# A change to a kernel

A Trainium2 kernel in raw Bass. Each change is traced through the code before it is run; then its result is given, and at the end why.

## The inputs

The reference program's inputs, by name, type and shape:

~~~text
L0_attn_a_x: float32 [1, 2048, 128]
L0_attn_a_Wq: float32 [128, 128]
L0_attn_a_Wk: float32 [128, 128]
L0_attn_a_Wv: float32 [128, 128]
L0_attn_b_Wq: float32 [128, 128]
L0_attn_b_bq: float32 [128]
L0_attn_b_Wk: float32 [128, 128]
L0_attn_b_bk: float32 [128]
L0_attn_b_Wv: float32 [128, 128]
L0_attn_b_bv: float32 [128]
L0_attn_b_Wp: float32 [128, 128]
L0_attn_b_bp: float32 [128]
L0_ffn_Wr: float32 [128, 8]
L0_ffn_br: float32 [8]
L0_ffn_W1: float32 [8, 128, 512]
L0_ffn_b1: float32 [8, 512]
L0_ffn_W2: float32 [8, 512, 128]
L0_ffn_b2: float32 [8, 128]
L1_attn_a_in_proj_w: float32 [512, 128]
L1_attn_a_conv_w: float32 [256, 1, 4]
L1_attn_a_conv_b: float32 [256]
L1_attn_a_x_proj_w: float32 [64, 256]
L1_attn_a_dt_proj_w: float32 [256, 64]
L1_attn_a_dt_proj_b: float32 [256]
L1_attn_a_A_log: float32 [256]
L1_attn_a_D: float32 [256]
L1_attn_a_out_proj_w: float32 [128, 256]
L1_attn_b_W_DQ: float32 [128, 32]
L1_attn_b_b_DQ: float32 [32]
L1_attn_b_W_UQ: float32 [32, 1024]
L1_attn_b_b_UQ: float32 [1024]
L1_attn_b_W_DKV: float32 [128, 32]
L1_attn_b_b_DKV: float32 [32]
L1_attn_b_W_UK: float32 [32, 1024]
L1_attn_b_b_UK: float32 [1024]
L1_attn_b_W_UV: float32 [32, 1024]
L1_attn_b_b_UV: float32 [1024]
L1_attn_b_W_QR: float32 [32, 256]
L1_attn_b_b_QR: float32 [256]
L1_attn_b_W_KR: float32 [128, 32]
L1_attn_b_b_KR: float32 [32]
L1_attn_b_W_O: float32 [1024, 128]
L1_attn_b_b_O: float32 [128]
L1_ffn_kernel: float32 [128, 128]
L1_ffn_bias: float32 [128]
L1_ffn_a: float32 [128, 16]
L1_ffn_b: float32 [16, 128]
L2_attn_a_W_in: float32 [128, 512]
L2_attn_a_conv_w: float32 [256, 1, 3]
L2_attn_a_conv_b: float32 [256]
L2_attn_a_W_B: float32 [256, 16]
L2_attn_a_W_C: float32 [256, 16]
L2_attn_a_A: float32 [16]
L2_attn_a_D: float32 [256]
L2_attn_a_W_out: float32 [256, 128]
L2_attn_b_wq: float32 [16, 128, 8]
L2_attn_b_bq: float32 [16, 1, 8]
L2_attn_b_wk: float32 [16, 128, 8]
L2_attn_b_bk: float32 [16, 1, 8]
L2_attn_b_wv: float32 [16, 128, 8]
L2_attn_b_bv: float32 [16, 1, 8]
L2_attn_b_wo: float32 [128, 128]
L2_attn_b_bo: float32 [128]
L2_ffn_wi: float32 [512, 128]
L2_ffn_bi: float32 [512]
L2_ffn_wo: float32 [128, 512]
L2_ffn_bo: float32 [128]
L2_ffn_lora_A: float32 [8, 16, 128]
L2_ffn_lora_B: float32 [8, 512, 16]
L2_ffn_gate_w: float32 [8, 128]
L2_ffn_gate_b: float32 [8]
L3_attn_a_Wq: float32 [128, 128]
L3_attn_a_Wk: float32 [128, 128]
L3_attn_a_Wv: float32 [128, 128]
L3_attn_a_Wkl: float32 [128, 128]
L3_attn_a_Wvl: float32 [128, 128]
L3_attn_a_haar_Wk: float32 [4, 8, 8]
L3_attn_a_haar_Wv: float32 [4, 8, 8]
L3_attn_a_haar_scale: float32 [4]
L3_attn_a_Wg: float32 [128, 256]
L3_attn_a_bg: float32 [128]
L3_attn_a_Wgo: float32 [1, 128]
L3_attn_a_bgo: float32 [1]
L3_attn_a_Wo: float32 [128, 128]
L3_attn_a_bo: float32 [128]
L3_attn_b_w_qkv: float32 [128, 384]
L3_attn_b_w_out: float32 [128, 128]
L3_attn_b_b_out: float32 [128]
L3_attn_b_mask_logits: float32 [5]
L3_ffn_gate_w: float32 [128, 8]
L3_ffn_gate_b: float32 [8]
L3_ffn_w1: float32 [8, 128, 512]
L3_ffn_b1: float32 [8, 512]
L3_ffn_w2: float32 [8, 512, 128]
L3_ffn_b2: float32 [8, 128]
~~~

## The kernel

This version passes the check below. Parts that the changes do not touch are left out, as marked.

~~~python
from contextlib import ExitStack
import numpy as np
import concourse.bass as bass
from concourse import mybir
F32 = mybir.dt.float32
BF16 = mybir.dt.bfloat16
ACT = mybir.ActivationFunctionType
ALU = mybir.AluOpType
AX = mybir.AxisListType
P = 128
T = 2048
D = 128
NT = T // P
CW = 512
NC = T // CW
# ... lines 16 to 23 left out
    def __init__(self, eng, sem, base=0, at=0):
        self.eng, self.sem, self.base, self.n = eng, sem, base, at
# ... lines 26 to 37 left out
    def sem(self, name):
        return self.nc.alloc_semaphore(f"{self.name}_{name}")
# ... lines 40 to 49 left out
def residual_and_norm(g, pairs=None, bias=None, routed=False, first=False, jobs=(), jobs_ready=None, tables_in=None, heads=None, router=None, tokens=None):
    last = g.last
    nc, X, yT, nT, ident = g.nc, g.X, g.yT, g.nT, g.ident
    HALF = CW // 2
    with Stage(g, "norm") as st:
# ... lines 55 to 61 left out
        XB = 2 if tokens is None else NC
# ... lines 63 to 76 left out
        ring = [head[0], head[1], back[0], back[1]]
# ... lines 78 to 108 left out
        def first_part(act, n):
# ... lines 110 to 112 left out
            else:
                act.wait_ge(summed, n + 1)
                b = steps[n][1].bias
                act.activation(part(0, n), ring[n % 4][:], ACT.Identity, bias=0.0 if b is None else b).then_inc(first_done, 1)
        def less_first(dve, n):
            dve.wait_ge(first_done, n + 1)
            rest = of(heads.rest, n)
            if heads.turned is not None:
                dve.tensor_tensor(rest, rest, part(0, n), ALU.subtract).then_inc(first_less, 1)
# ... lines 122 to 131 left out
        def less_second(dve, n):
            dve.wait_ge(second_done, n + 1)
            rest = of(heads.rest, n)
            dve.tensor_tensor(rest, rest, part(1, n), ALU.subtract).then_inc(second_less, 1)
# ... lines 136 to 139 left out
        with nc.Block() as block:
# ... lines 141 to 210 left out
            def _(dve):
# ... lines 212 to 236 left out
                def normalize(c):
# ... lines 238 to 243 left out
                    for i in mine(c):
                        dve.tensor_scalar(xn[:, c % XB, tile(i % TPC)], X[:, tile(i)], moments[:, i, 0:1], rstd[:, i:i + 1],
                                          ALU.subtract, ALU.mult).then_inc(xn_ready, 1)
# ... lines 247 to 495 left out
E_N = 8
# ... lines 497 to 514 left out
def probabilities(ch, dve, v, m1, tot, act_in, act_out):
# ... lines 516 to 518 left out
    dve.tensor_tensor(v[:], v[:], wide(m1), ALU.subtract).then_inc(act_in, 1)
# ... lines 520 to 576 left out
def load_results(g, eng, k, n):
    at = result_rows(n)
    rows_y = (g.yT, g.y2)[k]
    eng.dma_start(rows_y[:, at].rearrange("p (i d) -> p i d", d=D),
                  g.scratch["results"][k * T + at.start:k * T + at.stop, :].rearrange("(i p) d -> p i d", p=P)).then_inc(g.y_in[n], 16)
# ... lines 582 to 584 left out
def routed_experts(g, probability, name, b2):
    nc, W, v, X = g.nc, g.W, g.logits, g.X
    tokens, results = g.scratch["tokens"], g.scratch["results"]
    S, PICKS = SLOT_TILES, 2 * NT
    QUARTERS, PARTS = 4, 3
    PQ = PICKS // QUARTERS
    WB, XB, YB, AHEAD = 3, 10, 12, 8
# ... lines 592 to 595 left out
    with Stage(g, "routed") as st:
# ... lines 597 to 609 left out
        upto, first = st.sb("upto", [P, E_N, NT]), st.sb("first", [P, E_N, NT])
# ... lines 611 to 616 left out
        place = st.sb("place", [P, 2, PICKS])
# ... lines 618 to 623 left out
        empty, source = st.sb("empty", [P, S]), st.sb("source", [P, S], U32)
# ... lines 625 to 653 left out
        with nc.Block() as block:
# ... lines 655 to 663 left out
            def _(pool):
                def gather(s):
# ... lines 666 to 669 left out
                    pool.indirect_dma_start(x[s % XB][:], None, tokens, bass.IndirectOffsetOnAxis(ap=source[:, s:s + 1], axis=0)).then_inc(x_in[s % XB], 16)
# ... lines 671 to 804 left out
            def _(dve):
# ... lines 806 to 810 left out
                if not probability:
                    dve.tensor_tensor(e2[:], m2[:], m1[:], ALU.subtract).then_inc(act_in, 1)
# ... lines 813 to 827 left out
                dve.tensor_tensor(in_tile[:], W["slot_tiles"].unsqueeze(1).to_broadcast([P, PICKS, S]),
                                  place[:, 0, :].unsqueeze(2).to_broadcast([P, PICKS, S]), ALU.is_equal).then_inc(in_tile_ready, 1)
                for q in range(QUARTERS):
# ... lines 831 to 834 left out
                    dve.tensor_tensor(lane[:, n, :], W["lanes"].unsqueeze(1).to_broadcast([P, PQ, P]),
                                      place[:, 1, n].unsqueeze(2).to_broadcast([P, PQ, P]), ALU.is_equal).then_inc(lane_ready, 1)
# ... lines 837 to 843 left out
                dve.tensor_scalar(source[:], goal[:], T - 1, None, ALU.bitwise_and).then_inc(source_ready, 1)
# ... lines 845 to 899 left out
HIGH = P // 2
# ... lines 901 to 905 left out
def exp_steps(causal):
    if causal:
        which = [[(j, c, c) for c in range(NC)] for j in range(4)]
        which += [[(4 + i, 1, 1), (4 + i, 2, 2), (4 + i, 3, 3), (12 + i, 3, 4)] for i in range(4)]
        which += [[(8 + i, 2, 2), (8 + i, 3, 3), (9 + i, 2, 5), (9 + i, 3, 4)] for i in (0, 2)]
    else:
        which = [[(j, c, c) for c in range(NC)] for j in range(NT)]
# ... lines 913 to 915 left out
        for j, c, place in tiles:
# ... lines 917 to 922 left out
def max_units(causal):
# ... lines 924 to 929 left out
    units = []
    while len(units) < 24:
        if len(units) in SINGLES:
# ... lines 933 to 939 left out
class HeadRows:
# ... lines 941 to 945 left out
        self.k_parts = st.sb("k_parts", [P, 3, T], BF16)
# ... lines 947 to 970 left out
    def direct_keys(self, eng, h):
        for a in range(3):
            eng.dma_start(self.ks[h][3 * DH * a:3 * DH * (a + 1), :], self.k_parts[h * DH:(h + 1) * DH]).then_inc(self.rows_in[h], 16)
    def store_part(self, g, eng, a, at, done):
        heads = slice(at.start // DH, at.stop // DH)
        eng.dma_start(by_head(g.scratch["q_parts"])[heads, a * DH:(a + 1) * DH, :], self.q[a][at, :]).then_inc(done, 16)
        eng.dma_start(g.scratch["k_parts"][a, at, :], self.k[a][at, :]).then_inc(done, 16)
    def store(self, g, eng):
        for a in range(3):
            eng.dma_start(g.scratch["q_parts"][a], self.q[a][:]).then_inc(self.stored, 16)
            eng.dma_start(g.scratch["k_parts"][a], self.k[a][:]).then_inc(self.stored, 16)
        for a, t in enumerate(self.twice):
            eng.dma_start(g.scratch["q_parts"][3 + a], t[:]).then_inc(self.stored, 16)
def load_queries(g, eng, h, a, q_rows, arrived, halves=(0, 1)):
    part = g.scratch["q_parts"][a:a + 1, h * DH:(h + 1) * DH, :]
    n, at = 3 - a, (0, 3, 5)[a] * DH
    for low in (HIGH * x for x in halves):
        eng.dma_start(q_rows[low + at:low + at + n * DH, :], part.to_broadcast([n, DH, T])).then_inc(arrived, 16)
def load_keys(g, eng, h, a, k_rows, arrived, halves=(0, 1)):
    n, at = 3 - a, (0, 3, 5)[a] * DH
    for low in (HIGH * x for x in halves):
        eng.dma_start(k_rows[low + at:low + at + n * DH, :], g.scratch["k_parts"][0:n, h * DH:(h + 1) * DH, :]).then_inc(arrived, 16)
# ... lines 993 to 1003 left out
def head_loop(g, Vt, attnT, rows, causal):
    nc = g.nc
    groups, S = exp_steps(causal)
# ... lines 1007 to 1009 left out
    units = max_units(causal)
    U = len(units)
    SB, PS = 3, 12
    AHEAD = 7 if causal else 8
# ... lines 1014 to 1025 left out
    with Stage(g, "heads") as st:
# ... lines 1027 to 1029 left out
        pslot = [st.sb(f"p{i}", [P, CW]) for i in range(PS)]
# ... lines 1031 to 1062 left out
        with nc.Block() as block:
# ... lines 1064 to 1123 left out
            def _(pe):
                def max_pass(xs):
                    for x in xs:
# ... lines 1127 to 1132 left out
                        for b in range(0, w, CW):
                            n = min(CW, w - b)
                            low = HIGH if b and h else 0
# ... lines 1136 to 1212 left out
                pe.wait_ge(mx_taken, HEADS * U)
# ... lines 1214 to 1253 left out
            def _(dve):
                def join_max(h):
                    dve.wait_ge(mx_taken, U * (h + 1))
# ... lines 1257 to 1516 left out
def clipped_scan(g, e, u, z, D_skip, states):
# ... lines 1518 to 1520 left out
    with Stage(g, "clipped") as st:
# ... lines 1522 to 1525 left out
        with nc.Block() as block:
            @block.vector
            def _(dve):
# ... lines 1529 to 1540 left out
                def end(n):
# ... lines 1542 to 1544 left out
                    dve.tensor_tensor(minus_end[:, i, c:c + 1], limits[i][:, last, 1:2], states[i][:, last:last + 1], ALU.subtract).then_inc(ended, 1)
                def leave(n):
                    i, c = pieces[n]
                    dve.wait_ge(with_skip, n + 1)
                    dve.tensor_tensor(u[i][:, chunk(c)], u[i][:, chunk(c)], limits[i][:, chunk(c), 1], ALU.subtract).then_inc(summed, 1)
# ... lines 1550 to 1729 left out
def lora_experts(g):
    nc, nT, yT, W, ready = g.nc, g.nT, g.yT, g.W, g.loaded["L2f"]
    BANKS, UNITS = 4, NC * NF
    with ExitStack() as stages:
# ... lines 1734 to 1737 left out
        st = stages.enter_context(Stage(g, "lora"))
# ... lines 1739 to 1748 left out
        with nc.Block() as block:
            @block.tensor
            def _(pe):
# ... lines 1752 to 1767 left out
                def first(u):
# ... lines 1769 to 1807 left out
            def _(act):
# ... lines 1809 to 1811 left out
                def relu(u, which, there, done):
# ... lines 1813 to 1816 left out
                    act.activation(hr[which][u % 2][:], hps[u % BANKS][:], ACT.Relu, bias=W["L2f_bi"][:, f:f + 1]).then_inc(done, 1)
# ... lines 1818 to 1826 left out
            def _(dve):
                out = Chain(dve, o_ready)
                def masked(c, which):
                    dve.wait_ge(e_ready, 2 * c + which + 1)
                    dve.tensor_tensor(am[which][:, chunk(c)], aT[:, chunk(c)], eps[:], ALU.mult).then_inc(am_ready, 1)
# ... lines 1832 to 1851 left out
MLA_H, DC, DK = 8, 32, 128
MLA_SCALE = 1.0 / float(np.sqrt(DK + DC))
KC = 2 * DC
TRIPLE = 3 * DC
def latent_attention(g):
    nc, W, ready, nT = g.nc, g.W, g.loaded["L1b"], g.nT
    with Stage(g, "mla_mem") as mem:
        keys = mem.sb("keys", [P, T])
# ... lines 1860 to 1865 left out
        with Stage(g, "mla_loop_mem") as lm:
            kh = [lm.sb(f"kh{i}", [P, T]) for i in range(3)]
            cq = kh[2]
# ... lines 1869 to 1872 left out
            residual_and_norm(g, *g.pending, jobs=[Job(keys, [(W["L1b_Wk2"], nT)], W["L1b_bk2"]),
                                                   Job(cq, [(W["L1b_Wq"], nT)], W["L1b_bq"])], jobs_ready=ready)
            with Stage(g, "mla_prep") as st:
                vps = st.ps("vps", [P, NT, DC])
                gps = st.ps("gps", [P, MLA_H, DC + 1])
# ... lines 1878 to 1883 left out
                def copies(rows, source):
                    return [(maps[rows, :, :].rearrange("p h (r a) -> p h r a", r=4), source[:, :, 0:DC].unsqueeze(2).to_broadcast([DC, MLA_H, 4, DC])),
                            (tilt[rows, :], source[:, :, DC])]
                with nc.Block() as block:
                    @block.tensor
                    def _(pe):
                        uq, uk, uv, wo = (W[f"L1b_{n}"].rearrange("p (h j) -> p h j", h=MLA_H) for n in ("UQ1T", "UKT", "UVT", "WO"))
                        for h in range(MLA_H):
                            for low in (0, KC):
                                ins = pe.matmul(gps[low:low + DC, h, :], uk[:, h, :], uq[:, h, :], start=True, stop=True, tile_position=(0, low))
                        ins.then_inc(g_ready, 1)
                        for i in range(NT):
                            ins = pe.matmul(vps[:, i, :], nT[:, tile(i)], W["L1b_Wk"][:, 0:DC], start=True, stop=True)
# ... lines 1897 to 1905 left out
                    def _(pool):
# ... lines 1907 to 1910 left out
                        for c in range(NC):
                            r = slice(DC * c, DC * (c + 1))
                            pool.tensor_copy(queries[r, :], cq[r, chunk(c)]).then_inc(copied, 1)
                    @block.vector
                    def _(dve):
# ... lines 1916 to 1919 left out
                        dve.memset(Vt[:, :, DC:2 * DC], 1.0)
                        dve.memset(rough_q[TRIPLE:TRIPLE + 3, :], 1.0)
                        dve.wait_ge(g_ready, 1)
                        for low in (0, KC):
                            for out, value in copies(slice(low, low + DC), gps[low:low + DC, :, :]):
                                dve.tensor_copy(out, value)
                        for c in range(2):
                            at = slice(2 * CW * c, 2 * CW * (c + 1))
                            dve.wait_ge(rounded, c + 1)
                            dve.tensor_tensor(rough_q[KC:TRIPLE, at], cq[KC:TRIPLE, at], rough_q[KC:TRIPLE, at], ALU.subtract)
                        dve.wait_ge(v_ready, 1)
                        dve.tensor_tensor(Vt[:, :, 0:DC], vps[:], W["L1b_bkv"].unsqueeze(1).to_broadcast([P, NT, DC]), ALU.add)
# ... lines 1932 to 1938 left out
                    def _(act):
                        for low in (DC, KC + DC):
                            for out, value in copies(slice(low, low + DC), rope[low:low + DC]):
                                act.activation(out, value, ACT.Identity)
                        for c in range(2):
                            at = slice(2 * CW * c, 2 * CW * (c + 1))
                            act.activation(rough_q[0:TRIPLE, at], cq[0:TRIPLE, at], ACT.Identity).then_inc(rounded, 1)
# ... lines 1946 to 1951 left out
            latent_head_loop(g, kh, queries, rough_q, q_side, minus, keys, maps, tilt, Vt, pc)
        residual_and_norm(g, [(pc[0], Bm[:, 0, :]), (pc[1], Bm[:, 1, :])], ybias[:])
def latent_head_loop(g, kh, queries, rough_q, q_side, minus, keys, maps, tilt, Vt, pc):
    nc = g.nc
    S = NT * 2
    U = NT * 2
    RING = 3
# ... lines 1959 to 1965 stand in the diff
    DIRECT = 12
    ADDS = DIRECT - 1
    PARTS = 3 * NT
    LASTH = MLA_H - 1
    K_ROWS = TRIPLE + 3
    with Stage(g, "latent_heads") as st:
        ring = [st.ps(f"ring{i}", [P, 2 * CW]) for i in range(RING)]
# ... lines 1973 to 1975 left out
        tilt_rows = misc[:].bitcast(BF16)
        rough_k = [st.sb(f"rough_k{i}", [P, T], BF16) for i in range(2)]
        tiltT = st.sb("tiltT", [PARTS, MLA_H, P], BF16)
# ... lines 1979 to 1984 stand in the diff
        mx = st.sb("mx", [P, NT, 2])
        m, mrest = misc[:, P:P + NT], misc[:, P + NT:P + 2 * NT]
        mparts = st.sb("mparts", [P, P // NT, NT], BF16)
        mT = [st.sb(f"mT{i}", [P, P], BF16) for i in range(2)]
        m_in = [st.sem(f"m_in{i}") for i in range(2)]
        tilt_in = [st.sem(f"tilt_in{i}") for i in range(2)]
        (k_ready, k_copied, k_rounded, k_rest, sc_ready, ex_done, pv_done, z_done, mx_ready, mx_taken, m_split,
         m_turned, m_copied, o_copied, o_out, dve_done, dve_cleared) = (st.sem(n) for n in (
             "k_ready", "k_copied", "k_rounded", "k_rest", "sc_ready", "ex_done", "pv_done", "z_done",
             "mx_ready", "mx_taken", "m_split", "m_turned", "m_copied", "o_copied", "o_out", "dve_done", "dve_cleared"))
        tilt_ready, tilt_split_done, tilt_split, tilt_turned, tilt_scaled, tilt_copied = (st.sem(n) for n in (
            "tilt_ready", "tilt_split_done", "tilt_split", "tilt_turned", "tilt_scaled", "tilt_copied"))
# ... lines 1997 to 1999 left out
        def rows_of(h):
            return pc[h // 4][DC * (h % 4):DC * (h % 4 + 1), :]
        def slot(p, h):
            return pslot[(S * h + p) % SLOTS]
# ... lines 2004 to 2006 left out
            if p // 2 < DIRECT:
                done, base = sums_done(h)
                eng.wait_ge(done[p % 2], base + max(1, p // 2))
# ... lines 2010 to 2036 stand in the diff
            done, base = sums_done(h)
            eng.wait_ge(ex_done, S * h + 2 * j + x + 1)
            if j > 1:
                eng.wait_ge(done[x], base + j - 1)
            so_far = slot(x, h)[:] if j == 1 else psum[h % 2][:, x, :]
            eng.tensor_tensor(psum[h % 2][:, x, :], so_far, slot(2 * j + x, h)[:], ALU.add).then_inc(done[x], 1)
        with nc.Block() as block:
            @block.sync
            def _(sp):
                def store(sp, h):
                    sp.wait_ge(o_divided, h + 1)
                    for c in range(NC if h + 1 < MLA_H else 2):
                        q = DC * c
# ... lines 2050 to 2073 stand in the diff
                    for j in range(1, DIRECT):
                        for x in range(2):
                            add_pair(pool, h, j, x)
            @block.tensor
            def _(pe):
                def make_keys(h, pair):
                    wait_for_banks(pe, ("keys", h, pair))
                    for x in range(2):
                        half = slice(KC * x, KC * (x + 1))
                        pe.matmul(bank(("keys", h, pair), x), maps[half, h, :], keys[half, chunk(2 * pair + x)], start=True, stop=True).then_inc(k_ready, 1)
# ... lines 2084 to 2092 stand in the diff
                                        start=True, stop=True)
                    ins.then_inc(mx_ready, 1)
                def turn_max(h):
                    pe.wait_ge(m_split, h + 1)
                    if h >= 2:
                        pe.wait_ge(o_divided, h - 1)
                    pe.transpose(tps, mparts[:].rearrange("p a t -> p (a t)"), g.ident_bf[:]).then_inc(m_turned, 1)
# ... lines 2100 to 2106 stand in the diff
                        r = slice(DC * c, DC * (c + 1))
                        pe.matmul(bank(("score", h, p), x), kh[h % 3][r, tile(p // 2)], queries[r, :], start=True, stop=False,
                                  tile_position=(DC * c, 0))
                    for x in range(2):
                        c = 2 * (p % 2) + x
                        r = slice(DC * c, DC * (c + 1))
                        pe.matmul(bank(("score", h, p), x), minus[r, :], q_side[h % 2][r, :], start=False, stop=True,
                                  tile_position=(DC * c, 0)).then_inc(sc_ready, 1)
                def product(h, j):
# ... lines 2116 to 2124 left out
                    if j >= DIRECT:
                        for c in range(NC):
                            pe.matmul(misc[DC * c:DC * (c + 1), :], Vt[:, 0, DC:2 * DC], at[c], start=(j == DIRECT), stop=False,
                                      tile_position=(0, DC * c))
                    for c in range(NC):
                        ins = pe.matmul(ops[DC * c:DC * (c + 1), :], Vt[:, j, 0:DC], at[c], start=(j == 0), stop=(j == NT - 1),
                                        tile_position=(0, DC * c))
                    ins.then_inc(pv_done, 1)
                def denominators(h):
# ... lines 2134 to 2136 left out
                    for c in range(NC):
                        ins = pe.matmul(misc[DC * c:DC * (c + 1), :], Vt[:, 0, DC:2 * DC],
                                        psum[h % 2][:, c // 2, (c % 2) * CW:(c % 2 + 1) * CW],
                                        start=False, stop=True, tile_position=(0, DC * c))
                    ins.then_inc(z_done, 1)
                for pair in range(2):
                    make_keys(0, pair)
                for t in range(NT):
                    ins = pe.matmul(ops[:, 8 * t:8 * (t + 1)], keys[0:KC, tile(t)], tilt[0:KC, :], start=True, stop=True)
                ins.then_inc(tilt_ready, 1)
                pe.wait_ge(tilt_split, 1)
# ... lines 2148 to 2158 stand in the diff
                pe.wait_ge(tilt_copied, 1)
                turn_max(0)
                for u in range(AHEAD // 2, AHEAD):
                    max_pair(1, u)
                pe.wait_ge(tilt_scaled, 1)
                for h in range(MLA_H):
                    for p in range(S):
                        scores(h, p)
                        if p % 2:
                            for unit in maxima_at(h, p - 1):
                                max_pair(*unit)
                            if p > 1:
                                product(h, p // 2 - 1)
                            elif h:
# ... lines 2173 to 2180 stand in the diff
                            turn_max(h + 1)
                product(LASTH, NT - 1)
                denominators(LASTH)
            @block.scalar
            def _(act):
                def take_keys(h, pair):
                    at, n = half_of(pair), 2 * h + pair + 1
# ... lines 2188 to 2193 stand in the diff
                        act.wait_ge(m_in[h % 2], 16 * 3 * NC * (h // 2))
                    act.activation(mT[h % 2][:], tps, ACT.Identity).then_inc(m_copied, 1)
                def take_product(h):
# ... lines 2197 to 2200 left out
                for pair in range(2):
                    take_keys(0, pair)
                act.wait_ge(tilt_turned, 1)
                act.activation(tiltT[:], tilt_rows[0:PARTS, :].rearrange("p (h q) -> p h q", q=P), ACT.Identity).then_inc(tilt_copied, 1)
# ... lines 2205 to 2216 stand in the diff
                            taken(act, old_p, old_h)
                        act.activation(slot(p, h)[:], pair_of(("score", h, p))[:], ACT.Exp, scale=MLA_SCALE,
# ... lines 2219 to 2226 stand in the diff
                act.wait_ge(o_divided, MLA_H)
                for c in range(2, NC):
                    act.dma_start(rows_of(LASTH)[:, chunk(c)], osb[DC * c:DC * (c + 1), :]).then_inc(o_late, 16)
                act.wait_ge(o_late, 32)
            @block.vector
            def _(dve):
                LINKS = 6
                def split_tilt():
# ... lines 2235 to 2238 left out
                    dve.nop().then_inc(tilt_split, 1)
                def rest_of_keys(h, pair):
                    dve.wait_ge(k_rounded, 2 * h + pair + 1)
                    low = rough_k[h % 2][DC:KC, half_of(pair)]
                    dve.wait_ge(k_copied, 2 * h + pair + 1)
                    dve.tensor_tensor(low, pair_of(("keys", h, pair))[DC:KC, :], low, ALU.subtract).then_inc(k_rest, 1)
                def maximum(h, u):
                    dve.wait_ge(mx_ready, U * h + u + 1)
                    dve.tensor_reduce(mx[:, u % NT, u // NT:u // NT + 1], pair_of(("max", h, u))[:], AX.X, ALU.max).then_inc(mx_taken, 1)
                def split_max(h):
                    dve.wait_ge(mx_taken, U * (h + 1))
# ... lines 2250 to 2260 left out
                    dve.tensor_tensor(osb[:], misc[:], osb[:], ALU.mult).then_inc(o_divided, 1)
                dve.memset(mparts[:], 0.0).then_inc(dve_cleared, 1)
                split_tilt()
# ... lines 2264 to 2274 stand in the diff
                for u in range(AHEAD):
                    maximum(1, u)
                for h in range(MLA_H):
                    for p in range(S):
                        if p % 2:
                            for q in (p - 1, p):
                                for unit in maxima_at(h, q):
                                    maximum(*unit)
                                    if unit[1] == U - 1:
# ... lines 2284 to 2291 stand in the diff
                            invert(h - 1, INVERT.index(p))
                        if h and p == INVERT[-1] + 2:
                            divide(h - 1)
# ... lines 2295 to 2303 left out
def load_nine(g, sp, h, q_rows, k_rows, arrived):
    q = by_head(g.scratch["q_parts"])[h].unsqueeze(1).to_broadcast([3 * DH, 3, T])
    sp.dma_start(q_rows[0:PAIRS * DH, :], q).then_inc(arrived, 16)
    k = g.scratch["k_parts"][0:3, h * DH:(h + 1) * DH, :].rearrange("a d t -> d a t")
    for a in range(3):
        sp.dma_start(k_rows[3 * DH * a:3 * DH * (a + 1), :], k).then_inc(arrived, 16)
NINE_IN = 16 * 4
LOCAL_SETS = 5
DIRECT = 2
DIRECT_IN = 16 * 6
LOCAL_FILLED = 4
def local_head_loop(g, Vt, attnT, rows_of):
# ... lines 2316 to 2319 left out
    def rows_there(h):
        first = DIRECT_IN if h % LOCAL_SETS < DIRECT else NINE_IN + (16 if h % LOCAL_SETS == LOCAL_FILLED else 0)
        return first + NINE_IN * (h // LOCAL_SETS)
# ... lines 2323 to 2327 left out
    TURN_AT.update({G * h - 5: h for h in range(3, HEADS)})
    with Stage(g, "local_heads") as st:
# ... lines 2330 to 2336 left out
        pslot = [st.sb(f"p{i}", [P, CW]) for i in range(4)]
# ... lines 2338 to 2358 left out
        with nc.Block() as block:
# ... lines 2360 to 2412 left out
            def _(pe):
                def max_group(n):
# ... lines 2415 to 2421 left out
                    for low in range(0, P, STRIP):
                        pe.matmul(bank[low:low + STRIP, 0:TPC * NEAR], g.ident_bf[:, low:low + STRIP], seen[:], start=True, stop=False,
                                  tile_position=(0, low))
                    for c in range(TPC):
                        for low in range(0, P, STRIP):
                            at = P * (TPC * x + c) + low
                            begin = max(at - WINDOW, 0)
                            ins = pe.matmul(bank[low:low + STRIP, NEAR * (c + 1) - (at + STRIP - begin):NEAR * (c + 1)], q[:, at:at + STRIP],
                                            k[:, begin:at + STRIP], start=False, stop=(c == TPC - 1), tile_position=(0, low))
# ... lines 2431 to 2436 left out
                def scores(n):
# ... lines 2438 to 2444 left out
                    for low in range(0, P, STRIP):
                        pe.matmul(s[low:low + STRIP, :], g.ident_bf[:, low:low + STRIP], seen[:], start=True, stop=False, tile_position=(0, low))
                    for b in range(2 * TPC):
                        at = BLOCK_Q * (2 * TPC * x + b)
                        begin = max(at - WINDOW, 0)
                        for low in range(0, P, STRIP):
                            ins = pe.matmul(s[low:low + STRIP, BLOCK_Q * b:BLOCK_Q * (b + 1)], k[:, begin + low:begin + low + STRIP],
# ... lines 2452 to 2489 left out
            def _(act):
# ... lines 2491 to 2504 left out
                for n in range(N):
# ... lines 2506 to 2509 left out
                    act.activation(pslot[n % 4][:], sps[n % 3][:], ACT.Exp, scale=SCALE).then_inc(ex_done, 1)
# ... lines 2511 to 2539 left out
    act.activation(e, e, ACT.Exp, scale=-1.0).then_inc(exp_ready, 1)
# ... lines 2541 to 2549 left out
RING = 5
# ... lines 2551 to 2616 left out
def linear_levels(g, qp, qtok, ntok, Wc, tri, means, own_head, fixed_in, glob):
    nc, nT = g.nc, g.nT
    with Stage(g, "linear") as st:
# ... lines 2620 to 2648 left out
        with nc.Block() as block:
            @block.tensor
            def _(pe):
# ... lines 2652 to 2679 left out
                def key_prefix(n):
                    pe.wait_ge(k_ready, n // 2 + 1)
# ... lines 2682 to 2714 left out
            def _(act):
                def key_halves(p):
                    act.wait_ge(kv_ready, p + 1)
                    if p >= 2:
                        act.wait_ge(k_ready, p - 1)
# ... lines 2720 to 2722 left out
                    if p >= RING:
                        act.wait_ge(den_ready, 2 * (p - RING) + 2)
                        act.wait_ge(state_summed, carried(2 * (p - RING) + 1) + (0 if (2 * (p - RING) + 1) % NT == NT - 1 else 1))
                    act.activation(v1[p % RING][:, :, 0:VH], kvps[:, :, P:2 * P], ACT.Identity).then_inc(v_ready, 1)
# ... lines 2727 to 2743 left out
                act.wait_ge(ones_set, RING)
# ... lines 2745 to 2805 left out
            def _(pool):
                def keys(p):
                    pool.wait_ge(rounded, 2 * p + 2)
                    pool.wait_ge(r_ready, p + 1)
                    if p >= RING:
                        pool.wait_ge(den_ready, 2 * (p - RING) + 2)
                        pool.wait_ge(state_summed, carried(2 * (p - RING) + 1) + (0 if (2 * (p - RING) + 1) % NT == NT - 1 else 1))
                    pool.tensor_tensor(ktok[p % RING][:], e[p % 2][:], r[p % 2][:], ALU.add).then_inc(k_ready, 1)
                def products(n):
                    pool.wait_ge(k_ready, n // 2 + 1)
# ... lines 2816 to 2839 left out
                pool.wait_ge(ones_set, RING)
                for p in range(2):
                    keys(p)
                for n in range(STEPS):
                    products(n)
                    if n % 2 and n + 3 < STEPS:
                        keys((n + 3) // 2)
# ... lines 2847 to 2859 left out
def global_channels(g, glob_tok, local, glob, diff):
    nc = g.nc
    with Stage(g, "global_out") as st:
        back = [st.ps(f"back{c}", [P, CW]) for c in range(NC)]
        turned, copied, taken = st.sem("turned"), st.sem("copied"), st.sem("taken")
        with nc.Block() as block:
# ... lines 2866 to 2877 left out
            def _(dve):
                for c in range(NC):
                    dve.wait_ge(copied, c + 1)
                    dve.tensor_tensor(diff[:, chunk(c)], local[:, chunk(c)], back[c][:], ALU.subtract).then_inc(taken, 1)
def hale_attention(g):
    nc, nT, W, ready = g.nc, g.nT, g.W, g.loaded["L3a"]
    with Stage(g, "hale_mem") as mem:
# ... lines 2885 to 2908 left out
        with Stage(g, "hale_global") as st:
# ... lines 2910 to 2931 left out
                        ch = Chain(dve, done)
                        ch.link(dve.tensor_tensor(kl[:], kl[:], alpha[:], ALU.mult))
                        ch.link(dve.tensor_tensor(kl[:], kl[:], glob[:], ALU.add))
# ... lines 2935 to 2941 stand in the diff
    def put(group, name, rows):
        rows = np.asarray(rows)
        groups.setdefault(group, []).append((name, rows.reshape(rows.shape[0], -1)))
# ... lines 2945 to 3027 left out
    rope = np.concatenate([b["W_QR"], b["b_QR"][None]]).reshape(DC + 1, MLA_H, DC).transpose(2, 1, 0).reshape(DC, MLA_H * (DC + 1))
# ... lines 3029 to 3037 left out
    for level in range(LEVELS):
        for n in ("haar_Wk", "haar_Wv"):
# ... lines 3040 to 3042 left out
            haar.append(full[:, by_column] if n == "haar_Wv" else full)
# ... lines 3044 to 3074 left out
def hale_fixed():
    s, t = np.arange(P)[:, None], np.arange(P)[None, :]
    parts = [(s <= t) * 1.0]
    for level in range(LEVELS):
        size = 2 ** (level + 1)
        parts.append(np.where((s <= t) & (s // size == t // size), (np.float32(1.0) / (t % size + 1).astype(np.float32)), 0.0))
    parts.append(np.kron(np.eye(HEADS), np.ones((DH, 1))))
# ... lines 3082 to 3108 left out
def shape_constants():
# ... lines 3110 to 3127 left out
    pair = np.zeros((3 * P, 32))
# ... lines 3129 to 3140 left out
    g.nc, g.out_dram, g.big, g.scratch, g.stage_count = nc, out_dram, big, scratch, 0
# ... lines 3142 to 3159 left out
        at = 0
# ... lines 3161 to 3197 left out
                    dve.tensor_copy(t[0:32, :], g.W["pair"][:, i * P:(i + 1) * P])
# ... lines 3199 to 3209 left out
        g.last = False
# ... lines 3211 to 3231 left out
def kernel(**inputs):
# ... lines 3233 to 3237 left out
    def external(name, array):
        arrays[name] = np.ascontiguousarray(array)
        return nc.dram_tensor(name, arrays[name].shape, F32, kind="ExternalInput").ap()
# ... lines 3241 to 3244 left out
        at = 0
# ... lines 3246 to 3252 left out
    at, const_cols = 0, []
# ... lines 3254 to 3260 left out
    scratch = {name: nc.dram_tensor(f"scratch_{name}", shape, dt).ap() for name, shape, dt in SCRATCH}
# ... lines 3262 to 3265 left out
~~~

## The check

Each version is built for the chip and then run in the instruction-level simulator with its race detector on. The run must end, and the outputs must be finite and agree with the reference within bounds. A version can fail by a data race, a semaphore race, a deadlock, NaN or inf, wrong values, a read of memory that it has not written, or a refusal by the build. The simulator fills memory that was never written with NaN and refuses most reads of bytes that still belong to an earlier tile.

## Change 1, to the kernel above

~~~diff
--- before.py
+++ after.py
@@ -1959,7 +1959,7 @@
     SLOTS = 6
     AHEAD = 10
     SUMS = 9
-    MAKE = (13, 17)
+    KEPT = 2
     TURNED = 25
     LAG = 3
     INVERT = (11, 12, 13, 14)
@@ -1979,6 +1979,13 @@
         tilt_bias = st.sb("tilt_bias", [P, MLA_H, NT])
         psum = [st.sb(f"psum{i}", [P, 2, 2 * CW]) for i in range(2)]
         pslot = [st.sb(f"p{i}", [P, 2 * CW]) for i in range(SLOTS)]
+        STAGED = 2 * (MLA_H - KEPT)
+        staged = [t[:] for t in pslot[2:6]]
+        staged_rough = [t[:].rearrange("p x t -> p (x t)").bitcast(BF16)[:, 0:2 * CW] for t in psum]
+        staged_made, staged_rest = st.sem("staged_made"), st.sem("staged_rest")
+        staged_out = [st.sem(f"staged_out{i}") for i in range(4)]
+        staged_rough_out = [st.sem(f"staged_rough_out{i}") for i in range(2)]
+        kh_in = [st.sem(f"kh_in{i}") for i in range(3)]
         tilt_rest = pslot[0][:, 0:P].rearrange("p (h t) -> p h t", h=MLA_H)
         tilt_parts = pslot[1][:].bitcast(BF16)[:, 0:MLA_H * PARTS].rearrange("p (h a t) -> p h a t", h=MLA_H, a=3)
         osb = st.sb("osb", [P, CW])
@@ -2010,27 +2017,33 @@
         def maxima_at(h, p):
             v = h * U + p + AHEAD
             return [(1 + v // U, v % U)] if v < U * LASTH else []
-        passes = [("keys", 0, 0), ("keys", 0, 1)] + [("max", 0, u) for u in range(4)] + [("keys", 1, 0), ("keys", 1, 1)]
-        passes += [("max", 0, u) for u in range(4, U)] + [("max", 1, u) for u in range(AHEAD)]
+        STAGE_AT = {4 + 2 * i: i for i in range(STAGED)}
+        passes = [("keys", 0, 0), ("keys", 0, 1)] + [("max", 0, u) for u in range(2)] + [("keys", 1, 0), ("keys", 1, 1)]
+        for u in range(2, U):
+            passes += [("keys", KEPT + STAGE_AT[u] // 2, STAGE_AT[u] % 2)] if u in STAGE_AT else []
+            passes.append(("max", 0, u))
+        passes += [("max", 1, u) for u in range(AHEAD)]
+        home = [n % RING for n in range(len(passes))]
         for h in range(MLA_H):
-            for p in range(S):
-                passes.append(("score", h, p))
-                if p % 2:
-                    passes += [("max", *unit) for q in (p - 1, p) for unit in maxima_at(h, q)]
-                if h + 2 < MLA_H and p in MAKE:
-                    passes.append(("keys", h + 2, MAKE.index(p)))
+            for j in range(NT):
+                units = maxima_at(h, 2 * j) + maxima_at(h, 2 * j + 1)
+                passes += [("score", h, 2 * j), ("score", h, 2 * j + 1)] + [("max", *unit) for unit in units]
+                first = j % 2
+                home += [first, 2, 1 - first, first] if units else [(2 * j) % RING, (2 * j + 1) % RING]
         place = {which: n for n, which in enumerate(passes)}
+        previous = [max((m for m in range(n) if home[m] == home[n]), default=None) for n in range(len(passes))]
         def pair_of(which):
-            return ring[place[which] % RING]
+            return ring[home[place[which]]]
         def bank(which, x):
             return pair_of(which)[:, x * CW:(x + 1) * CW]
         freed = {place["score", h, p]: (ex_done, S * h + p + 1) for h in range(MLA_H) for p in range(S)}
         freed.update({place["max", h, u]: (mx_taken, U * h + u + 1) for h in range(MLA_H) for u in range(U)})
-        freed.update({place["keys", h, x]: (k_rest, 2 * h + x + 1) for h in range(MLA_H) for x in range(2)})
+        freed.update({place["keys", h, x]: (k_rest, 2 * h + x + 1) for h in range(KEPT) for x in range(2)})
+        freed.update({place["keys", KEPT + i // 2, i % 2]: (staged_made, 2 * i + 2) for i in range(STAGED)})
         assert sorted(freed) == list(range(len(passes)))
         def wait_for_banks(pe, which):
-            if place[which] >= RING:
-                pe.wait_ge(*freed[place[which] - RING])
+            if previous[place[which]] is not None:
+                pe.wait_ge(*freed[previous[place[which]]])
         def half_of(pair):
             return slice(2 * CW * pair, 2 * CW * (pair + 1))
         def add_pair(eng, h, j, x):
@@ -2050,24 +2063,48 @@
                         sp.dma_start(rows_of(h)[:, chunk(c)], osb[q:q + DC, :]).then_inc(o_out, 16)
                 def load_tilt(h):
                     sp.dma_start(rough_k[h % 2][TRIPLE:K_ROWS, :], tiltT[:, h, :]).then_inc(tilt_in[h % 2], 16)
+                def load_keys(h):
+                    for c in range(NC):
+                        sp.dma_start(kh[h % 3][DC * c:DC * (c + 1), :], g.scratch["latent_keys"][h]).then_inc(kh_in[h % 3], 16)
+                def load_rough(h):
+                    sp.dma_start(rough_k[h % 2][0:TRIPLE, :], g.scratch["latent_rough"][h]).then_inc(tilt_in[h % 2], 16)
                 sp.wait_ge(tilt_copied, 1)
                 load_tilt(0)
                 load_tilt(1)
+                for i in range(STAGED):
+                    h, at = KEPT + i // 2, half_of(i % 2)
+                    sp.wait_ge(staged_made, 2 * i + 2)
+                    sp.dma_start(g.scratch["latent_keys"][h][:, at], staged[i % 4][0:DC, :]).then_inc(staged_out[i % 4], 16)
+                    sp.wait_ge(staged_rest, i + 1)
+                    sp.dma_start(g.scratch["latent_rough"][h][:, at], staged_rough[i % 2][0:TRIPLE, :]).then_inc(staged_rough_out[i % 2], 16)
                 for h in range(MLA_H):
                     sp.wait_ge(m_copied, h + 1)
                     for c in range(NC):
                         for a in range(3):
                             at = a * NT + TPC * c
                             sp.dma_start(q_side[h % 2][DC * c + a:DC * c + a + 1, :], mT[h % 2][at:at + TPC, :]).then_inc(m_in[h % 2], 16)
+                    if h == 0:
+                        for i in range(4):
+                            sp.wait_ge(staged_out[i], 16 * STAGED // 4)
+                        for i in range(2):
+                            sp.wait_ge(staged_rough_out[i], 16 * STAGED // 2)
                     if h + 2 < MLA_H:
                         sp.wait_ge(sc_ready, 2 * S * h + 1)
+                        load_rough(h + 2)
                         load_tilt(h + 2)
+                        load_keys(h + 2)
                     if h:
                         store(sp, h - 1)
                 store(sp, MLA_H - 1)
                 sp.wait_ge(o_out, 16 * NC * (MLA_H - 1) + 32)
             @block.gpsimd
             def _(pool):
+                for i in range(STAGED):
+                    low = staged_rough[i % 2][DC:KC, :]
+                    pool.wait_ge(staged_made, 2 * i + 2)
+                    pool.tensor_tensor(low, staged[i % 4][DC:KC, :], low, ALU.subtract).then_inc(staged_rest, 1)
+                for i in range(2):
+                    pool.wait_ge(staged_rough_out[i], 16 * STAGED // 2)
                 for h in range(LASTH):
                     if h >= 2:
                         pool.wait_ge(z_done, h - 1)
@@ -2084,9 +2121,10 @@
                 def max_pair(h, u):
                     i, pair = u % NT, u // NT
                     if i == 0:
-                        pe.wait_ge(k_rest, 2 * h + pair + 1)
+                        if h < KEPT:
+                            pe.wait_ge(k_rest, 2 * h + pair + 1)
                     if u == 0:
-                        pe.wait_ge(tilt_in[h % 2], 16 * (h // 2 + 1))
+                        pe.wait_ge(tilt_in[h % 2], 16 * (1 + 2 * (h // 2)))
                     wait_for_banks(pe, ("max", h, u))
                     for x in range(2):
                         ins = pe.matmul(bank(("max", h, u), x), rough_q[0:K_ROWS, tile(i)], rough_k[h % 2][0:K_ROWS, chunk(2 * pair + x)],
@@ -2100,7 +2138,10 @@
                 def scores(h, p):
                     if p == 0:
                         pe.wait_ge(m_in[h % 2], 16 * 3 * NC * (h // 2 + 1))
-                        pe.wait_ge(k_copied, 2 * h + 2)
+                        if h < KEPT:
+                            pe.wait_ge(k_copied, 2 * h + 2)
+                        else:
+                            pe.wait_ge(kh_in[h % 3], 16 * NC * (h // 3 + (0 if h % 3 < KEPT else 1)))
                     wait_for_banks(pe, ("score", h, p))
                     for x in range(2):
                         c = 2 * (p % 2) + x
@@ -2148,11 +2189,13 @@
                 for h in range(MLA_H):
                     ins = pe.transpose(tilt_rows[0:PARTS, h * P:(h + 1) * P], tilt_parts[:, h].rearrange("p a t -> p (a t)"), g.ident_bf[:])
                 ins.then_inc(tilt_turned, 1)
-                for u in range(4):
+                for u in range(2):
                     max_pair(0, u)
                 for pair in range(2):
                     make_keys(1, pair)
-                for u in range(4, U):
+                for u in range(2, U):
+                    if u in STAGE_AT:
+                        make_keys(KEPT + STAGE_AT[u] // 2, STAGE_AT[u] % 2)
                     max_pair(0, u)
                 for u in range(AHEAD // 2):
                     max_pair(1, u)
@@ -2173,8 +2216,6 @@
                                 product(h - 1, NT - 1)
                             for unit in maxima_at(h, p):
                                 max_pair(*unit)
-                        if h + 2 < MLA_H and p in MAKE:
-                            make_keys(h + 2, MAKE.index(p))
                         if h and p == SUMS:
                             denominators(h - 1)
                         if h + 1 < MLA_H and p == TURNED:
@@ -2188,6 +2229,17 @@
                     act.wait_ge(k_ready, 2 * n)
                     act.activation(rough_k[h % 2][0:TRIPLE, at], pair_of(("keys", h, pair))[0:TRIPLE, :], ACT.Identity).then_inc(k_rounded, 1)
                     act.activation(kh[h % 3][:, at], pair_of(("keys", h, pair))[:], ACT.Identity).then_inc(k_copied, 1)
+                def stage_keys(i):
+                    source = pair_of(("keys", KEPT + i // 2, i % 2))
+                    act.wait_ge(k_ready, 2 * (2 * KEPT + i + 1))
+                    if i == 0:
+                        act.wait_ge(tilt_split, 1)
+                    if i >= 2:
+                        act.wait_ge(staged_rough_out[i % 2], 16 * (i // 2))
+                    act.activation(staged_rough[i % 2][0:TRIPLE, :], source[0:TRIPLE, :], ACT.Identity).then_inc(staged_made, 1)
+                    if i >= 4:
+                        act.wait_ge(staged_out[i % 4], 16 * (i // 4))
+                    act.activation(staged[i % 4][0:KC, :], source[0:KC, :], ACT.Identity).then_inc(staged_made, 1)
                 def copy_max(h):
                     act.wait_ge(m_turned, h + 1)
                     if h >= 2:
@@ -2205,12 +2257,18 @@
                 act.activation(tilt_bias[:], ops[:, 0:MLA_H * NT].rearrange("p (t h) -> p h t", h=MLA_H), ACT.Identity, scale=MLA_SCALE).then_inc(tilt_scaled, 1)
                 for pair in range(2):
                     take_keys(1, pair)
+                for i in range(STAGED):
+                    stage_keys(i)
                 copy_max(0)
                 act.wait_ge(tilt_scaled, 1)
                 for h in range(MLA_H):
                     for p in range(S):
                         n = S * h + p
                         act.wait_ge(sc_ready, 2 * n + 2)
+                        if n == 2:
+                            act.wait_ge(staged_rest, STAGED)
+                        if 2 <= n < SLOTS:
+                            act.wait_ge(staged_out[n - 2], 16 * STAGED // 4)
                         if n >= SLOTS:
                             old_h, old_p = (n - SLOTS) // S, (n - SLOTS) % S
                             act.wait_ge(pv_done, NT * old_h + old_p // 2 + 1)
@@ -2219,8 +2277,6 @@
                                        bias=tilt_bias[:, h, p // 2:p // 2 + 1]).then_inc(ex_done, 1)
                         if h and p == 1:
                             take_product(h - 1)
-                        if h + 2 < MLA_H and p in MAKE:
-                            take_keys(h + 2, MAKE.index(p))
                         if h + 1 < MLA_H and p == TURNED:
                             copy_max(h + 1)
                 take_product(LASTH)
@@ -2264,11 +2320,11 @@
                 for pair in range(2):
                     rest_of_keys(0, pair)
                 dve.wait_ge(dve_cleared, 1)
-                for u in range(4):
+                for u in range(2):
                     maximum(0, u)
                 for pair in range(2):
                     rest_of_keys(1, pair)
-                for u in range(4, U):
+                for u in range(2, U):
                     maximum(0, u)
                 dve.wait_ge(tilt_copied, 1)
                 split_max(0)
@@ -2284,8 +2340,6 @@
                                         split_max(unit[0])
                         if h == LASTH and LAG <= p < 2 * DIRECT + LAG and (p - LAG) // 2:
                             add_pair(dve, h, (p - LAG) // 2, (p - LAG) % 2)
-                        if h + 2 < MLA_H and p - 1 in MAKE:
-                            rest_of_keys(h + 2, MAKE.index(p - 1))
                         if h and p in INVERT:
                             if p == INVERT[0]:
                                 dve.wait_ge(z_done, h)
@@ -2935,7 +2989,7 @@
             residual_and_norm(g, [(kl, W["L3a_Wo"])], W["L3a_bo"], router=(W["L3f_Wr"], W["L3f_br"], g.loaded["L3f"]), tokens=g.scratch["tokens"])
 SUBLAYERS = [first_attention, gated_experts, rotary_attention, gated_experts, causal_scan_layer, quantized_linear,
              latent_attention, quantized_linear, state_layer, lora_experts, plain_attention, lora_experts, hale_attention, masked_experts, filtered_attention, masked_experts]
-SCRATCH = [("q_parts", (5, P, T), BF16), ("k_parts", (3, P, T), BF16),
+SCRATCH = [("latent_keys", (MLA_H, DC, T), F32), ("latent_rough", (MLA_H, 3 * DC, T), BF16), ("q_parts", (5, P, T), BF16), ("k_parts", (3, P, T), BF16),
            ("tokens", (T, D), F32), ("results", (2 * T + SLOT_TILES * P, D), F32)]
 def layout(a):
     groups = {}
~~~

### Trace

1. Hunks in diff order.
- Constants: `MAKE` goes, `KEPT = 2` comes.
- New aliases: `staged` over `pslot[2:6]`, `staged_rough` over both `psum` tiles; 11 new semaphores.
- `passes`, `home`, `previous`, `freed`, `wait_for_banks`: a new assignment of the three PSUM pairs.
- SP: 12 staging stores, then `load_rough` and `load_keys` per head.
- Pool: 12 subtractions and a wait before its head loop.
- PE: changed waits in `max_pair` and `scores`; staged `make_keys` in the prologue, none in the head loop.
- ACT: `stage_keys`, extra waits on the first slots, no late `take_keys`.
- DVE: prologue split at 2 instead of 4; no late `rest_of_keys`.
- `SCRATCH`: two DRAM tensors.

2. Pass list against PE issue order. STAGED = 12 and STAGE_AT = {4:0, 6:1, ..., 26:11}. The list runs keys(0,0), keys(0,1), max(0,0..1), keys(1,0..1), then u = 2..31 with a staged key before each even u from 4 to 26, then max(1,0..9): 2+2+2+42+10 = 58. PE issues the same order, with `turn_max(0)` between max(1,4) and max(1,5). In the loop PE issues score 2j, score 2j+1, max for p-1, the product, max for p, which matches. `home` adds four entries when `units` is non-empty, so there must be exactly two. v = 32h+p+10 < 224: at h=6, p=20,21 give 222,223 and p=22 fails, so units come in twos. The lengths agree.

3. Is a PSUM pair rewritten while it is still read? `previous` is the latest earlier pass with the same home, and its release is awaited. The last prologue homes are n=55,56,57 → 1,2,0; score(0,0) on 0 awaits max(1,9), score(0,1) on 2 awaits max(1,8), the next max on 1 awaits max(1,7). Middle trip, j odd: homes 1,2,0,1; then j even: 0,2,1,0. Score 2j on 0 awaits the max on 0 of j-1; the last max on 0 awaits `ex_done` of score 2j. For keys with h<2, `k_rest` follows `k_copied`, so ACT and DVE have both read. For staged keys `staged_made` at 2i+2 is the second ACT read, and the pool reads SBUF only. At h=6, j=11 the homes become 1,2 and `previous` still finds the last user. All writes into a pair are guarded, collisions included.

4. Can the tighter ring deadlock? Max b waits for exp 2j; that exp needs slot n-6, freed by product j-3 and, through `taken`, the add that reads the slot, and PE has already issued product j-1 by then. Exp 2j-1, wanted by score 2j+1, needs product j-4. At j=0, h>0, max b needs only exp(h,0), issued before ACT's `take_product(h-1)`; and product(h-1,15) is issued ahead of max b. `denominators` comes at p=9, before DVE's first `invert` at p=11. No cycle in the printed lines; the bodies of `invert` and `denominators` are partly left out but unchanged.

5. Prologue cycle? PE's staged key i reuses the pair of key i-1 (period three) and waits `staged_made` 2i. ACT's `stage_keys(i)` waits on `k_ready` 2(5+i): four earlier key passes give 8, and i+1 more give 10+2i. It then waits on rough DMA i-2, which SP issues after `staged_rest` i-1, which the pool gives after `staged_made` 2(i-2)+2. Every link points to the same i or a lower one, and none of them closes on the same i. SP's first wait, `tilt_copied`, is met by ACT before staging. Max(1,3) needs DVE's maximum(1,0), which follows `split_max(0)`; that needs only head 0's maxima and `tilt_copied` in the printed lines. Closed.

6. Staging buffers, reuse. For i=4, `staged[0]` is rewritten after `staged_out[0] >= 16`. Does ACT also wait for the pool's read of `staged[0][DC:KC]` at i=0? There is no direct wait, but the earlier `staged_rough_out[0] >= 32` means rough DMA 2 landed; SP issued it after `staged_rest` 3, so pool trips 0..2 are finished. For i=11: `staged_rough_out[1] >= 80` covers trip 9 and the reuse is of trip 7. Closed. `staged_rough[i%2]` itself is free after the DMA of i-2.

7. Hand-back of these tiles. Exp n=2..5 writes `pslot[2..5]`; ACT waits `staged_rest` 12 at n=2 and `staged_out[n-2] >= 48` (3 DMAs of 16). `psum` goes to pool adds after both `staged_rough_out` reach 96 (6 DMAs each). DVE's adds come only at h=7, after pool and PE use of the same tile. Slots 0 and 1, with the tilt parts, are not staged; ACT waited `tilt_turned` before any exp.

8. Values and legality. `copies` replicates `r=4`, so each key product holds four equal 32-row groups. Staged rows 0:64 are written in fp32; rows 0:32 go to DRAM and are loaded to all four groups. Rough rows 0:96 are rounded copies, rows 32:64 become key minus rounded, as `rest_of_keys` makes them. The pool's operands are SBUF, all starting at partition 32; the Trainium skill's bar on GpSimd touching PSUM is respected. The DMAs keep dtype (fp32→fp32, bf16→bf16), so there is no cast on the SP queue. Shapes: [32,1024] and [96,1024] into halves of [32,2048] and [96,2048]. A `psum` tile viewed as bf16 has 4096 columns, of which 1024 are used. No new SBUF tile appears.

9. DRAM write before read. SP at h=0 waits all `staged_out` at 48 and `staged_rough_out` at 96 before any load. The Trainium skill says one queue does not order dependent DMAs and only the full completion count does; these are the full counts.

10. Reloaded keys. `load_rough(h+2)` and `load_keys(h+2)` follow `sc_ready >= 64h+1`. The last max of head h, u=31, is issued in head h-1 at p=21, so `rough_k[h%2]` is no longer read; the skill states that matmuls complete in program order. `kh[(h+2)%3]` was last read by head h-1's scores, also before. At h=0 it is `cq`, whose copies `queries` and `rough_q` come from the earlier block. Max(h+2,0) is issued around p=23 of head h, and SP has no wait on that later work.

11. Load counts. `tilt_in[h%2]`: h=2 wants 48 = tilt 0 + rough 2 + tilt 2; h=6 wants 112 = 16+3×32. `kh_in`: h=2 wants 64, h=3 and 4 want 64, h=5, 6, 7 want 128. Those are the totals issued on each. Can a later load's increments meet an earlier wait? Load h+2 is issued only after PE has passed the preceding wait on that semaphore, so no. The two DMAs sharing `tilt_in` are awaited together.

12. Removed waits. `k_rest` now ends at 4 and `k_copied` at 4, and both PE uses sit under `h < KEPT`. Uses of `MAKE` in left-out lines cannot be checked; every printed use is removed. Eleven semaphores more against the 256 on the core, of which some are reserved, cannot be totalled.

13. No fault follows from the printed lines. The riskiest access is ACT's rewrite of `staged[i % 4]` against the pool's read, closed by `act.wait_ge(staged_rough_out[i % 2], 16 * (i // 2))`. The forecast is that the version passes; what is left is the hidden lines and the semaphore total.

Verdict before the run: it passes the check (chance of passing: 87 in 100).

### Result

The version passed the check.

## Why change 1 passed

A near version failed with a data race:

~~~text
RaceCondition: Single-core race (core 0)
WRITE(21_latent_heads_p4) without proper synchronization with prior op READ(21_latent_heads_p4) that updates 21_latent_heads_staged_out2 to 48, but this WRITE only waited on 21_latent_heads_staged_out2 >= 32 since its last clear or decrement (21 increments before that are not counted). The prior op is SDMA packets on HWDGE queue of SP (qSPDynamicHW) engines 0,1,2,3,4,5,6,7,8,9,10,11,12,13,14,15 (#541 on engine 0).
[cut]
~~~

From that version to this one:

~~~diff
--- before.py
+++ after.py
@@ -2266,4 +2266,8 @@
                         n = S * h + p
                         act.wait_ge(sc_ready, 2 * n + 2)
+                        if n == 2:
+                            act.wait_ge(staged_rest, STAGED)
+                        if 2 <= n < SLOTS:
+                            act.wait_ge(staged_out[n - 2], 16 * STAGED // 4)
                         if n >= SLOTS:
                             old_h, old_p = (n - SLOTS) // S, (n - SLOTS) % S
~~~

The easiest place to break is the hand-back of `pslot[2:6]`. `staged[2]` is `pslot[4]`, which message items `p4` and `staged_out2` name. Trips i = 2, 6 and 10 use it, each with a store that adds 16 to `staged_out[2]`.

In `stage_keys(10)`, ACT waits `16 * (10 // 4)` = 32, which covers trips 2 and 6 only. The store of trip 10 brings the count to 48. SP waits for 48 before its loads, but that does not order ACT. In the near version the exp at n = 4 could therefore overwrite the slot while that store still read it: "only waited on 21_latent_heads_staged_out2 >= 32".

Here `act.wait_ge(staged_out[n - 2], 16 * STAGED // 4)` asks for 16 × 12 // 4 = 48, the total of three stores. `act.wait_ge(staged_rest, STAGED)` covers the pool's reads of rows `DC:KC`. SP issues a trip's store without waiting for that trip's pool read, so the slot's own `staged_out` count does not cover its last read. No run that lacks only the `staged_rest` wait is shown.

The rule is in the Trainium skill's DMA page: only the full completion count shows that a transfer is finished. In the message, the 32 that was awaited is the count of the two earlier stores, trips 2 and 6.

On a chip. No chip run of this version is shown, and a pass in the simulator leaves that open.

The trace in hindsight. The outcome holds. Step 7 decided it: "`staged_out[n-2] >= 48` (3 DMAs of 16)" is the very wait whose absence the near version's message reports. Step 13 ranked another access as riskiest, ACT's rewrite inside staging; that one is closed too, by the counts 32 at i = 4 and 80 at i = 11 that step 6 gives.

A count in step 1 is off: its "12 staging stores" on SP are 12 trips of two stores each, 24 in all, as the counts of step 7 imply. Nothing rests on it.

Steps 4 and 5 lean on bodies that are partly left out (`invert`, `denominators`, `split_max`), and step 12 on unseen uses of `MAKE` and the semaphore total. The pass settles these for the build and the simulator: no deadlock, no stale name, no shortage of semaphores.

To carry over. When a prologue borrows ring slots as DMA staging, check that the ring's first writer of each slot waits for the total count of that slot's stores and for every other engine's last read. The reuse wait inside the staging loop stops one transfer short.
